# A change to a kernel

A Trainium2 kernel in raw Bass. Each change is traced through the code before it is run; then its result is given, and at the end why.

## The inputs

From the reference program:

~~~python
kernel_name = 'mk_metaformer_d1_conv_nchw512_r2_cfd832'
~~~

The reference program's inputs, by name, type and shape:

~~~text
x: float32 [128, 256, 9, 9]
L0_conv_alpha: float32 [1]
L0_conv_sa_key_w: float32 [256, 1, 3, 3]
L0_conv_sa_key_bn: float32 [4, 256]
L0_conv_sa_att_w1: float32 [256, 16, 1, 1]
L0_conv_sa_att_bn: float32 [4, 256]
L0_conv_sa_att_w2: float32 [32, 8, 1, 1]
L0_conv_sa_att_b2: float32 [32]
L0_conv_se_key_w: float32 [81, 1, 9]
L0_conv_se_key_b: float32 [81]
L0_conv_se_att_w1: float32 [81, 162]
L0_conv_se_att_bn: float32 [4, 81]
L0_conv_se_att_w2: float32 [9, 81]
L0_conv_se_att_b2: float32 [9]
L0_conv_se_val_w: float32 [256, 1, 3, 3]
L0_conv_se_val_b: float32 [256]
L0_ffn_Wr: float32 [8, 256]
L0_ffn_br: float32 [8]
L0_ffn_W1: float32 [8, 256, 512]
L0_ffn_b1: float32 [8, 512]
L0_ffn_W2: float32 [8, 512, 256]
L0_ffn_b2: float32 [8, 256]
~~~

## The kernel

This version passes the check below. Parts that the changes do not touch are left out, as marked.

~~~python
import concourse.bass as bass
from concourse import mybir
from contextlib import ExitStack
BS, C, H, W = 128, 256, 9, 9
HW = H * W
HALVES = C // 128
PIX = 3
PIX_TURNS = HW // PIX
D = 9
EXPERTS, HID = 8, 512
BN_EPS, LN_C_EPS, LN_T_EPS = 1e-5, 1e-6, 1e-5
G = 4
GROUPS = BS // G
PAIRS = GROUPS // 2
TOK = G * HW
SUBS = 3
ROWS = SUBS * 128
TURNS = BS * HW // ROWS
KB = HID // 128
QUAD = 4
QUADS = C // QUAD
DEPTH = 4
CHUNK = 32
AUX = 4624
TAP_ROWS = 64 + 11
PIECE = 512
PIECES = EXPERTS * 4
WSCALE = 64.0
SLOTS = 256
REGION = BS * HW + SLOTS
MOST = (2 * BS * HW + EXPERTS * (SLOTS - 1)) // SLOTS
TILES = MOST + MOST % 2
BAND0, BAND1 = 132, 160
ZLEN = 264
BAND1_START = 96
CREDIT = 2
CREDITED = """k1_c k1_ev tr_c xt_c xb_c v_c ks_c pt_c e_c x1_c fin_c gel_c cv_p mb_p tq_p st_v0 st_v1
              st_v2 st_v3 lg_p raw_p msk_c t_c band_p w2_p xft_c lgr_c rl_p sent0 sent1 sent2 yst0 yst1 yo_c
              back_p""".split()
def metaformer_kernel(nc, x, taps, tap_bn, tap_rows, toeplitz_mask, ident, band_masks, rot_masks, zstrings,
                      key_bias, se_w1, se_bn, se_w2, sa_w1, sa_bn, sa_w2, sa_b2, alpha, router, router_bias,
                      lower, before, region_start, turn, ffn_w, ffn_b1, ffn_b2, out):
    fp32, fp16, bf16 = mybir.dt.float32, mybir.dt.float16, mybir.dt.bfloat16
    ALU, ACT, AX = mybir.AluOpType, mybir.ActivationFunctionType, mybir.AxisListType
    ctx = ExitStack()
    with ctx:
        def sb(name, shape, dt=fp32):
            return ctx.enter_context(nc.sbuf_tensor(name, shape, dt))
        def sem(name):
            return ctx.enter_context(nc.semaphore(name))
        def dram(name, shape):
            return nc.dram_tensor(name, shape, fp32, kind="Internal").ap()
# ... lines 53 to 56 left out
        ident_s = sb("ident_s", [128, 128])
# ... lines 58 to 80 left out
        def take(parts, *dims):
            n = 1
            for d in dims:
                n *= d
            a = pool_[0:parts, cursor[0]:cursor[0] + n]
            cursor[0] += n
            assert cursor[0] <= C * HW
            names = "abcde"[:len(dims)]
            if len(dims) > 1:
                a = a.rearrange(f"p ({' '.join(names)}) -> p {' '.join(names)}",
                                **{m: d for m, d in zip(names, dims)})
            return a
        aux = sb("aux", [128, AUX])
        aux_at = [0]
        def take_aux(parts, *dims, dt=fp32):
            n = 1
            for d in dims:
                n *= d
            words = n if dt != fp16 else n // 2
            a = aux[0:parts, aux_at[0]:aux_at[0] + words]
            aux_at[0] += words
            assert aux_at[0] <= AUX
            a = a if dt == fp32 else a.bitcast(dt)
            names = "abcde"[:len(dims)]
            if len(dims) > 1:
                a = a.rearrange(f"p ({' '.join(names)}) -> p {' '.join(names)}",
                                **{m: d for m, d in zip(names, dims)})
            return a
# ... lines 109 to 113 left out
        ps = ctx.enter_context(nc.psum_tensor("ps", [128, 8, 512], fp32))
# ... lines 115 to 147 left out
        cursor[0] = 0
        w_s = take(128, PIECES * PIECE).bitcast(fp16).rearrange("p (s n) -> p s n", s=2)
        b2_s = take(128, EXPERTS * C)
        stage_at = cursor[0]
        rin_s = take(128, 2, 2, C)
        yo_s = take(128, 2, 2, C)
        stage_s = pool_[:, stage_at:stage_at + 3 * PIECE].rearrange("p (a n) -> p a n", a=3)
        i32, u32 = mybir.dt.int32, mybir.dt.uint32
        pos_s = sb("pos_s", [128, TURNS * 6])
        wt_s = sb("wt_s", [128, TURNS * 6])
        idx_s = sb("idx_s", [128, SUBS, 6], u32)
        base_s = sb("base_s", [128, EXPERTS])
        til_s = sb("til_s", [128, 4, EXPERTS])
        tili_s = sb("tili_s", [128, 2, EXPERTS], i32)
        tabi_s = sb("tabi_s", [1, 2, TILES], i32)
        aux_at[0] = 0
        xf_s = take_aux(128, 3, SUBS, C)
        xs_s = [take_aux(128, HALVES, ROWS) for _ in range(2)]
        xs_at = stage_at + 3 * PIECE
        xs_s.append(pool_[:, xs_at:xs_at + HALVES * ROWS].rearrange("p (h t) -> p h t", h=HALVES))
        bs_s = take_aux(128, 3, SUBS, 10)
        pr_s = take_aux(128, SUBS, 4, EXPERTS)
        cmp_s = take_aux(128, SUBS, EXPERTS, 2, EXPERTS)
        hot_s = take_aux(128, SUBS, 3, EXPERTS)
        tot_s = take_aux(128, EXPERTS)
        at_s = take_aux(128, SUBS, EXPERTS)
        pick_s = take_aux(128, 4, 3, EXPERTS)
        aux_at[0] = 3 * SUBS * C
        tab_s = take_aux(1, 4, TILES)
        tcmp_s = take_aux(1, 2, TILES, EXPERTS)
        zero_s = take_aux(128, 2, C)
        aux_at[0] = 0
        xh_s = take_aux(128, 2, 2, HALVES * SLOTS, dt=fp16)
        hf_s = take_aux(128, KB * SLOTS)
        hh_s = take_aux(128, 2, 2, KB, SLOTS, dt=fp16)
        step_s = take_aux(128, 2, TURNS * 6)
        aux_at[0] = 0
        got_s = take_aux(128, 2, 6, C)
        mix_s = take_aux(128, SUBS, C)
        names = """tapc_c settle_g settle_v settle_p var_c root_c win_out w_in x_in0 x_in1 bn_c norm xn_out
                   k1_out0 k1_outm k1_out1 u_in0 u_in1 xp_c xb_c tr_c xt_c k1_c k1_ev tab_in mask_in tab_c xq_c rk_in0
                   rk_in1 mb_p mb_e0 mb_e1 tq_p pt_c cv_p v_c ks_c r1_c st_v0 st_v1 st_v2 st_v3 ch_d ch_g kq_in0
                   kq_in1 c_in0 c_in1 v_in0 v_in1 t_c se1_p a_c lg_p lgs_c ex_c ar_c arx_c raw_p msk_c sa1_p a2_c
                   l2_p l2m_c e_c band_p x1_c phase_a wst_in0 wst_in1 wst_in2 whi_c wlo_c b2_in rm_p rw_c xs_c
                   t1_p rl_p lgr_c var2_c ln_c rstd_c nmr_c probs_c ex2_c tot_c tri_p xft_c idx_c sent0 sent1
                   sent2 scat0 scat1 scat2 ends_c base_c pad_out tab_r rin0 rin1 tt_p xhi_c xlo_c h_p gel_c hhi_c
                   hlo_c w2_p yo_c yst0 yst1 idx2_c gat0 gat1 mx0_c mix_c back_p fin_c out_s""".split()
        S = {n: sem(n) for n in names}
        def by_pixel(buf):
            return buf[:, :].rearrange("b (c p) -> b p c", p=HW)
        x1_s = big[:, :].rearrange("p (h t) -> p h t", h=HALVES)
        W_IN = 16 * 19
        block = ctx.enter_context(nc.Block())
        @block.sync
        def _(sp):
            half = C * HW // 2
            for h in range(HALVES):
                sp.dma_start(big[:, h * half:(h + 1) * half], x[:, h * half:(h + 1) * half]).then_inc(S[f"x_in{h}"], 16)
            n = 0
            for dst, src in ((ident_s[:, :], ident), (band_s[:, :], band_masks), (rot_s[:, :], rot_masks),
                             (alpha_s[:, 0:1], alpha), (se_w1_s[:, :, :], se_w1), (se_w2_s[:, :], se_w2),
                             (se_bn_s[:, :], se_bn), (sa_w1_s[:, :, :, :], sa_w1), (sa_w2_s[:, :, :], sa_w2),
# ... lines 210 to 219 left out
            def load_bands(i, par):
                sp.wait_ge(S["k1_c"], i - 1 + CREDIT)
                src = u_d[bass.ds(i * PIX, PIX), :, :].rearrange("t c j -> c t j")
                sp.dma_start(u_s[:, par], src).then_inc(S[f"u_in{par}"], 16)
# ... lines 224 to 250 left out
            sp.wait_ge(S["k1_out1"], 16 * (QUADS // DEPTH))
            def load_pair(i, first=False):
                for par in range(2):
                    g = i * 2 + par
# ... lines 255 to 262 left out
                    for dst, src, come in ((kc_s, ks_d, "c_in"), (xc_s, xn_d, "c_in"), (kr_s, k1_d, "rk_in"),
                                           (xr_s, x, "rk_in")):
                        for h in range(HALVES):
                            sp.dma_start(dst[:, par, h],
                                         src[rows, h * 128 * HW:(h + 1) * 128 * HW]
                                         .rearrange("b (c p) -> c b p", p=HW)).then_inc(S[f"{come}{par}"], 16)
            load_pair(0, first=True)
            with sp.Fori(1, PAIRS) as i:
                load_pair(i)
            sp.wait_ge(S["x1_c"], GROUPS + CREDIT)
            sp.dma_start(b2_s, bass.AP(ffn_b2.tensor, 0, [[0, 128], [1, EXPERTS * C]])).then_inc(S["b2_in"], 16)
            def load_piece(n, slot):
                if not isinstance(n, int) or n >= 3:
                    sp.wait_ge(S["wlo_c"], n - 2)
                sp.dma_start(stage_s[:, slot:slot + 1, :],
                             ffn_w[bass.ds(n, 1), :, :].rearrange("n p c -> p n c")).then_inc(S[f"wst_in{slot}"], 16)
# ... lines 279 to 283 left out
            for n in range(TURNS, PIECES):
                load_piece(n, n % 3)
            sp.wait_ge(S["ends_c"], 1)
            for e in range(EXPERTS):
                first_free = sp.value_load(tili_s[0:1, 1, e:e + 1], min_val=e * REGION,
                                           max_val=(e + 1) * REGION - SLOTS)
                sp.dma_start(rows_d[bass.ds(first_free, SLOTS), :].rearrange("(s q) c -> q s c", q=128),
                             zero_s[:, :, :]).then_inc(S["pad_out"], 16)
            sp.dma_start(rows_d[EXPERTS * REGION:, :].rearrange("(s q) c -> q s c", q=128),
                         zero_s[:, :, :]).then_inc(S["pad_out"], 16)
            sp.wait_ge(S["pad_out"], 16 * (EXPERTS + 1))
            for k in range(3):
                sp.wait_ge(S[f"scat{k}"], 96 * (TURNS // 3))
            sp.wait_ge(S["base_c"], 1)
            sp.wait_ge(S["wlo_c"], PIECES)
            def load_rows(t, par):
                row = sp.value_load(tabi_s[0:1, 0, bass.ds(t, 1)], min_val=0, max_val=EXPERTS * REGION)
                sp.dma_start(rin_s[:, par], rows_d[bass.ds(row, SLOTS), :]
                             .rearrange("(s q) c -> q s c", q=128)).then_inc(S[f"rin{par}"], 16)
            def store_rows(t, par):
                sp.dma_start(y_d[bass.ds(t * SLOTS, SLOTS), :].rearrange("(s q) c -> q s c", q=128),
                             yo_s[:, par]).then_inc(S[f"yst{par}"], 16)
            load_rows(0, 0)
            load_rows(1, 1)
            for t in range(2):
                sp.wait_ge(S["tt_p"], t + 1)
                load_rows(t + 2, t)
            with sp.Fori(1, TILES // 2 - 1) as i:
                for par in range(2):
                    t = i * 2 + par
                    sp.wait_ge(S["tt_p"], t + 1)
                    load_rows(t + 2, par)
                    sp.wait_ge(S["yo_c"], t - 1 + CREDIT)
                    store_rows(t - 2, par)
            for t in range(TILES - 4, TILES):
                sp.wait_ge(S["yo_c"], t + 1 + CREDIT)
                store_rows(t, t % 2)
            for g in range(GROUPS):
                turns = -(-(g + 1) * TOK // ROWS)
                sp.wait_ge(S["fin_c"], turns + CREDIT)
                for h in range(HALVES):
                    sp.dma_start(out[g * G:(g + 1) * G, h * 128 * HW:(h + 1) * 128 * HW]
                                 .rearrange("b (c p) -> c b p", p=HW),
                                 x1_s[:, h, g * TOK:(g + 1) * TOK]
                                 .rearrange("c (b p) -> c b p", p=HW)).then_inc(S["out_s"], 16)
            sp.wait_ge(S["out_s"], 16 * HALVES * GROUPS)
        @block.tensor
        def _(pe):
            pe.wait_ge(S["w_in"], W_IN)
            def turn_pixels(i, par):
                pe.wait_ge(S["xp_c"], i + 1)
                pe.wait_ge(S["xt_c"], i - 1 + CREDIT)
                for k in range(PIX):
                    for h in range(HALVES):
                        at = (k % 2) * C + h * 128
                        last = nc.tensor.matmul(ps[:, 2 * par + k // 2, at:at + 128], xp_s[:, par, k, h * 128:(h + 1) * 128],
                                                ident_s[:, :], start=True, stop=True)
                last.then_inc(S["tr_c"], 1)
            def convolve_pixels(i, par, come):
                pe.wait_ge(S[f"u_in{par}"], 16 * come)
                pe.wait_ge(S["xt_c"], i + 1 + CREDIT)
                pe.wait_ge(S["k1_ev"], i - 1 + CREDIT)
                for k in range(PIX):
                    b, at = 4 + 2 * par + k // 2, (k % 2) * C
                    nc.tensor.matmul(ps[:, b, at:at + 132], xt_s[:, par, k, 0:128], u_s[:, par, k, 4:136],
                                     start=True, stop=False, skip_group_check=True)
                    last = nc.tensor.matmul(ps[:, b, at + 124:at + 256], xt_s[:, par, k, 128:256],
                                            u_s[:, par, k, 0:132], start=False, stop=True, skip_group_check=True)
                last.then_inc(S["k1_c"], 1)
# ... lines 353 to 360 left out
            def turn_quad(q, par):
                pe.wait_ge(S["xq_c"], q + 1)
                pe.wait_ge(S["pt_c"], q - 1 + CREDIT)
                for c in range(QUAD):
                    last = nc.tensor.matmul(ps[0:HW, 4 + par, c * BS:(c + 1) * BS], xq_s[:, par, c, :],
                                            ident_s[:, :], start=True, stop=True)
                last.then_inc(S["tq_p"], 1)
# ... lines 368 to 403 left out
            last.then_inc(S["rm_p"], 1)
            def keys(g, par, i, first=False):
                pe.wait_ge(S[f"kq_in{par}"], 32 * (i + 1))
                if not first:
                    pe.wait_ge(S["a_c"], 2 * g)
                for n in range(2):
                    for k in range(2):
                        last = nc.tensor.matmul(ps[0:HW, n, :], se_w1_s[:, k, :],
                                                kq_s[:, par, k, 2 * n:2 * n + 2, :].rearrange("p b j -> p (b j)"),
                                                start=k == 0, stop=k == 1)
                    last.then_inc(S["se1_p"], 1)
            def spatial_1(g, par, i):
                pe.wait_ge(S[f"c_in{par}"], 64 * (i + 1))
                pe.wait_ge(S["e_c"], g + CREDIT)
                for h in range(HALVES):
                    nc.tensor.matmul(ps[:, 2 + h, 0:TOK], sa_w1_s[:, h, 0, :],
                                     kc_s[:, par, h, :, :].rearrange("p b n -> p (b n)"), start=True, stop=False)
                    nc.tensor.matmul(ps[:, 2 + h, 0:TOK], sa_w1_s[:, h, 1, :],
                                     xc_s[:, par, h, :, :].rearrange("p b n -> p (b n)"),
                                     start=False, stop=True).then_inc(S["sa1_p"], 1)
            def spatial_2(g):
                for h in range(HALVES):
                    pe.wait_ge(S["a2_c"], g * 2 + h + 1)
                    nc.tensor.matmul(ps[:, 2 + h, 0:TOK], sa_w2_s[:, h, :], a2_s[:, h, :],
                                     start=True, stop=True).then_inc(S["l2_p"], 1)
            def tap_logits(g, par):
                pe.wait_ge(S["a_c"], 2 * g + 2)
                pe.wait_ge(S["a2_c"], 2 * g + 1)
                for j in range(G * 2):
                    last = nc.tensor.matmul(ps[:, 2, TOK + j * D:TOK + (j + 1) * D],
                                            a_s[:, par, j // 2, (j % 2) * 128:(j % 2 + 1) * 128],
                                            se_w2_s[:, :], start=True, stop=True)
                last.then_inc(S["lg_p"], 1)
            def unmasked(g, par, i):
                pe.wait_ge(S["arx_c"], i)
                for n in range(2):
                    pe.wait_ge(S["msk_c"], 2 * g - 1 + n + CREDIT)
                    for b in range(2):
                        for h in range(HALVES):
                            last = nc.tensor.transpose(ps[:, 5 - n, b * C + h * 128:b * C + (h + 1) * 128],
                                                       arx_s[:, par * 8 + (2 * n + b) * 2 + h, :], ident_s[:, :])
                    last.then_inc(S["raw_p"], 1)
            def band(g, par, i):
# ... lines 447 to 460 left out
                last.then_inc(S["band_p"], 1)
            def pe_turn(i, first=False, front=True, back=True, late=True):
                if front:
                    keys(2 * i, 0, i, first)
# ... lines 465 to 489 left out
            def token_rows(r, slot):
                pe.wait_ge(S["xs_c"], r + 1)
                if not isinstance(r, int) or r > 2:
                    pe.wait_ge(S["xft_c"], r - 2 + CREDIT)
                for s in range(SUBS):
                    for h in range(HALVES):
                        last = nc.tensor.transpose(
                            ps[:, 2 * slot + s // 2, (s % 2) * C + h * 128:(s % 2) * C + (h + 1) * 128],
                            xs_s[slot][:, h, s * 128:(s + 1) * 128], ident_s[:, :])
                last.then_inc(S["t1_p"], 1)
            def token_logits(r, slot):
                pe.wait_ge(S["lgr_c"], r + CREDIT)
                for s in range(SUBS):
                    for h in range(HALVES):
                        last = nc.tensor.matmul(ps[:, 6, s * EXPERTS:(s + 1) * EXPERTS],
                                                xs_s[slot][:, h, s * 128:(s + 1) * 128], router_s[:, h, :],
                                                start=h == 0, stop=h == 1)
                last.then_inc(S["rl_p"], 1)
            def places(r):
                pe.wait_ge(S["tot_c"], r + 1)
                nc.tensor.matmul(ps[:, 7, 0:EXPERTS], before_s[:, :], tot_s[:, :], start=True, stop=True)
                nc.tensor.matmul(ps[:, 7, EXPERTS:2 * EXPERTS], ones_s[:, :], tot_s[:, :],
                                 start=True, stop=True).then_inc(S["tri_p"], 1)
            token_rows(0, 0)
            token_rows(1, 1)
            token_logits(0, 0)
            with pe.Fori(0, TURNS // 3 - 1) as i:
                for k in range(3):
                    token_rows(i * 3 + k + 2, (k + 2) % 3)
                    token_logits(i * 3 + k + 1, (k + 1) % 3)
                    places(i * 3 + k)
            for r in range(TURNS - 3, TURNS):
                if r + 2 < TURNS:
                    token_rows(r + 2, (r + 2) % 3)
                if r + 1 < TURNS:
                    token_logits(r + 1, (r + 1) % 3)
                places(r)
            def turn_rows(t, par, come, first=False):
                pe.wait_ge(S[f"rin{par}"], 16 * come)
                if not first:
                    pe.wait_ge(S["xlo_c"], t - 1)
                for h in range(HALVES):
                    for s in range(2):
                        last = nc.tensor.transpose(ps[:, par, h * SLOTS + s * 128:h * SLOTS + (s + 1) * 128],
                                                   rin_s[:, par, s, h * 128:(h + 1) * 128], ident_s[:, :])
                last.then_inc(S["tt_p"], 1)
            def up(t, par, first=False):
                e = pe.value_load(tabi_s[0:1, 1, bass.ds(t, 1)], min_val=0, max_val=EXPERTS - 1)
                pe.wait_ge(S["xlo_c"], t + 1)
                if not first:
                    pe.wait_ge(S["gel_c"], 4 * (t - 1) + CREDIT)
                pe.sem_inc(S["settle_p"], 1)
                for j in range(KB):
                    o = ps[:, 2 + 2 * par + j // 2, (j % 2) * SLOTS:(j % 2 + 1) * SLOTS]
                    n = 0
                    for k in range(HALVES):
                        for a, b in ((0, 0), (0, 1), (1, 0)):
                            last = nc.tensor.matmul(o, w_s[:, a, bass.ds(e * (4 * PIECE) + (k * HID + j * 128), 128)],
                                                    xh_s[:, par, b, k * SLOTS:(k + 1) * SLOTS],
                                                    start=n == 0, stop=n == 5)
                            n += 1
                    last.then_inc(S["h_p"], 1)
            def down(t, par):
                e = pe.value_load(tabi_s[0:1, 1, bass.ds(t, 1)], min_val=0, max_val=EXPERTS - 1)
                pe.wait_ge(S["hlo_c"], t + 1)
                pe.wait_ge(S["yo_c"], t - 1 + CREDIT)
                for s in range(2):
                    n = 0
                    for j in range(KB):
                        for a, b in ((0, 0), (0, 1), (1, 0)):
                            last = nc.tensor.matmul(ps[:, 6 + par, s * C:(s + 1) * C],
                                                    hh_s[:, par, a, j, s * 128:(s + 1) * 128],
                                                    w_s[:, b, bass.ds(e * (4 * PIECE) + (2 * PIECE + j * C), C)],
                                                    start=n == 0, stop=n == 11)
                            n += 1
                last.then_inc(S["w2_p"], 1)
            pe.wait_ge(S["tab_r"], 1)
            pe.wait_ge(S["wlo_c"], PIECES)
            turn_rows(0, 0, 1, first=True)
            turn_rows(1, 1, 1, first=True)
            up(0, 0, first=True)
            with pe.Fori(0, TILES // 2 - 1) as i:
                for k in range(2):
                    t = i * 2 + 1 + k
                    turn_rows(t + 1, k, i + 2)
                    up(t, 1 - k)
                    down(t - 1, k)
            up(TILES - 1, 1)
            down(TILES - 2, 0)
            down(TILES - 1, 1)
            with pe.Fori(0, TURNS) as g:
                pe.wait_ge(S["mix_c"], g + 1)
                pe.wait_ge(S["fin_c"], g + CREDIT)
                for h in range(HALVES):
                    for s in range(SUBS):
                        last = nc.tensor.transpose(ps[:, h, s * 128:(s + 1) * 128], mix_s[:, s, h * 128:(h + 1) * 128],
                                                   ident_s[0:128, 0:128])
                last.then_inc(S["back_p"], 1)
        @block.vector
        def _(dve):
            done = {"before": 0, "links": 0, "roots": 0}
            def start(ins):
                done["links"] += 1
                ins.then_inc(S["ch_d"], 1)
            def settled():
                dve.wait_ge(S["ch_d"], done["before"] + done["links"])
            def link(ins):
                start(ins)
                settled()
            def inverse_root(var, eps, scale, dst):
                nc.vector.tensor_scalar(dst, var, scale, eps, ALU.mult, ALU.add).then_inc(S["var_c"], 1)
                done["roots"] += 1
                dve.wait_ge(S["root_c"], done["roots"])
                link(nc.vector.reciprocal(dst, dst))
            early, unroll = 60, 15
            def pixel_statistics(first, pixels, run, chans, part):
                with dve.Fori(0, pixels // run) as i:
                    for k in range(run):
                        at = bass.ds(i * run + (first + k), 1)
                        ins = nc.vector.bn_stats(bn_s[:, at, part:part + 2, :].rearrange("p n e s -> p (n e s)"),
                                                 by_pixel(big)[:, at, chans].rearrange("p n c -> p (n c)"))
                    ins.then_inc(S["bn_c"], 1)
# ... lines 612 to 632 left out
            def xn_back(i, par):
                dve.wait_ge(S["xp_c"], i + 1)
                dve.sem_inc(S["settle_v"], 1)
                nc.vector.tensor_copy(by_pixel(big)[:, bass.ds(i * PIX, PIX), :], xp_s[:, par]).then_inc(S["xb_c"], 1)
            def k1_out(i, par):
                dve.wait_ge(S["k1_c"], i + 1 + CREDIT)
                for k in range(0, PIX, 2):
                    n = min(2, PIX - k)
                    ins = nc.vector.tensor_tensor(by_pixel(pool_)[:, bass.ds(i * PIX + k, n), :],
                                                  ps[:, 4 + 2 * par + k // 2, 0:n * C].rearrange("p (k c) -> p k c", k=n),
                                                  kb_s[:, bass.ds(i * PIX + k, n)].unsqueeze(2).to_broadcast([128, n, C]),
                                                  ALU.add)
                ins.then_inc(S["k1_ev"], 1)
# ... lines 646 to 718 left out
            def mask_bands(g):
                for n in range(2):
                    dve.wait_ge(S["raw_p"], g * 2 + n + 1 + CREDIT)
                    raw = ps[:, 5 - n, :].rearrange("p (b c) -> p b c", b=2)
                    nc.vector.tensor_tensor(a0_s[:, 2 * n:2 * n + 2, :], raw[:, :, 0:BAND0],
                                            band_s[:, 0:BAND0].unsqueeze(1).to_broadcast([128, 2, BAND0]), ALU.mult)
                    nc.vector.tensor_tensor(a1_s[:, 2 * n:2 * n + 2, :], raw[:, :, BAND1_START:C],
                                            band_s[:, BAND0:].unsqueeze(1).to_broadcast([128, 2, BAND1]),
                                            ALU.mult).then_inc(S["msk_c"], 1)
            def x1_rows(g):
                return x1_s[:, :, bass.ds(g * TOK, TOK)]
            def without_band(g, par):
                dve.wait_ge(S["e_c"], g + 1 + CREDIT)
                sm, e3 = sm_s[:, par], e_s[:, par].rearrange("p h b n -> p (h b) n")
                nc.vector.reciprocal(sm[:, 0, :], sm[:, 3, :])
                link(nc.vector.tensor_tensor(e3, e3, xc_s[:, par].rearrange("p h b n -> p (h b) n"), ALU.mult))
                link(nc.vector.tensor_tensor(e3, e3, sm[:, 0, :].unsqueeze(2).to_broadcast([128, HALVES * G, HW]),
                                             ALU.mult))
                link(nc.vector.tensor_tensor(e3, e3, kc_s[:, par].rearrange("p h b n -> p (h b) n"), ALU.add))
                dve.wait_ge(S["r1_c"], g + 1)
                nc.vector.scalar_tensor_tensor(x1_rows(g), e_s[:, par].rearrange("p h b n -> p h (b n)"),
                                               alpha_s[:, 1:2], kr_s[:, par].rearrange("p h b n -> p h (b n)"),
                                               ALU.mult, ALU.add).then_inc(S["t_c"], 1)
            def add_band(g):
                dve.wait_ge(S["band_p"], g + 1 + CREDIT)
                dve.wait_ge(S["t_c"], g + 1 + CREDIT)
                rows = x1_rows(g)
                nc.vector.tensor_tensor(rows, rows, ps[:, 6:8, 0:TOK], ALU.add).then_inc(S["x1_c"], 1)
            wide = [128, G * 4, D]
            def tap_maximum(i):
                link(nc.vector.reduce_max(st_s[:, 0, :], lg_s, axis=AX.X))
                nc.vector.tensor_tensor(lg_s, lg_s, st_s[:, 0, :].unsqueeze(2).to_broadcast(wide),
                                        ALU.subtract).then_inc(S["lgs_c"], 1)
# ... lines 752 to 804 left out
            def low_piece(n, slot):
                dve.wait_ge(S["whi_c"], n + 1)
                cols = bass.ds(n * PIECE, PIECE)
                nc.vector.scalar_tensor_tensor(w_s[:, 1, cols], stage_s[:, slot], WSCALE, w_s[:, 0, cols],
                                               ALU.mult, ALU.subtract).then_inc(S["wlo_c"], 1)
            def row_part(slot, s):
                return nc.vector.bn_stats(bs_s[:, slot, s, 0:6],
                                          ps[:, 2 * slot + s // 2, (s % 2) * C:(s % 2 + 1) * C])
            def row_total(slot):
                bs = bs_s[:, slot]
                dve.sem_inc(S["settle_v"], 1)
                for s in range(SUBS):
                    ins = nc.vector.bn_aggr(bs[:, s, 6:8], bs[:, s, 0:6])
                link(ins)
                nc.vector.tensor_scalar(bs[:, :, 8:9], bs[:, :, 7:8], LN_T_EPS, None, ALU.add).then_inc(S["var2_c"], 1)
            def row_offset(r, slot):
                bs = bs_s[:, slot]
                dve.wait_ge(S["rstd_c"], r + 1)
                nc.vector.scalar_tensor_tensor(bs[:, :, 9:10], bs[:, :, 6:7], -1.0, bs[:, :, 8:9],
                                               ALU.mult, ALU.mult).then_inc(S["nmr_c"], 1)
# ... lines 825 to 909 left out
            nc.vector.memset(zero_s[:, :, :], 0.0)
            nc.vector.tensor_copy(tili_s[:, 1, :], base_s[:, :]).then_inc(S["ends_c"], 1)
            for n in range(TURNS, PIECES):
                low_piece(n, n % 3)
# ... lines 914 to 931 left out
            link(nc.vector.reduce_sum(tab_s[:, 1, :], tcmp_s[:, 1], axis=AX.X))
            nc.vector.tensor_scalar(tab_s[:, 2, :], tab_s[:, 0, :], float(EXPERTS), float(SLOTS), ALU.is_lt, ALU.mult)
            link(nc.vector.tensor_tensor(tab_s[:, 1, :], turn_s[:, :], tab_s[:, 1, :], ALU.subtract))
            link(nc.vector.tensor_tensor(tab_s[:, 1, :], tab_s[:, 1, :], tab_s[:, 2, :], ALU.mult))
            link(nc.vector.scalar_tensor_tensor(tab_s[:, 2, :], tab_s[:, 0, :], float(REGION), tab_s[:, 1, :],
                                                ALU.mult, ALU.add))
            link(nc.vector.tensor_scalar(tab_s[:, 3, :], tab_s[:, 0, :], float(EXPERTS - 1), None, ALU.min))
            link(nc.vector.tensor_copy(tabi_s[:, 0, :], tab_s[:, 2, :]))
            nc.vector.tensor_copy(tabi_s[:, 1, :], tab_s[:, 3, :]).then_inc(S["base_c"], 1)
            for k in range(3):
                dve.wait_ge(S[f"scat{k}"], 96 * (TURNS // 3))
            dve.wait_ge(S["pad_out"], 16 * (EXPERTS + 1))
            dve.wait_ge(S["b2_in"], 16)
            dve.sem_inc(S["tab_r"], 1)
            def split_rows(t, par):
                dve.wait_ge(S["xhi_c"], t + 1)
                nc.vector.tensor_tensor(xh_s[:, par, 1, :], ps[:, par, :], xh_s[:, par, 0, :],
                                        ALU.subtract).then_inc(S["xlo_c"], 1)
            def split_hidden(t, par):
                dve.wait_ge(S["gel_c"], 4 * (t + 1) + CREDIT)
                hi, lo = (hh_s[:, par, k].rearrange("p j n -> p (j n)") for k in range(2))
                nc.vector.tensor_copy(hi, hf_s).then_inc(S["hhi_c"], 1)
                dve.wait_ge(S["hhi_c"], t + 1)
                nc.vector.tensor_tensor(lo, hf_s, hi, ALU.subtract).then_inc(S["hlo_c"], 1)
            def scaled_rows(t, par, k):
                e = dve.value_load(tabi_s[0:1, 1, bass.ds(t, 1)], min_val=0, max_val=EXPERTS - 1)
                dve.wait_ge(S["w2_p"], t + 1 + CREDIT)
                dve.wait_ge(S[f"yst{par}"], 16 * k + CREDIT)
                nc.vector.scalar_tensor_tensor(yo_s[:, par], ps[:, 6 + par, :].rearrange("p (s c) -> p s c", s=2),
                                               1.0 / WSCALE, b2_s[:, bass.ds(e * C, C)].unsqueeze(1)
                                               .to_broadcast([128, 2, C]), ALU.mult, ALU.add).then_inc(S["yo_c"], 1)
            split_rows(0, 0)
            split_rows(1, 1)
            pos, new, other = pos_s[:, :], step_s[:, 0, :], step_s[:, 1, :]
            link(nc.vector.tensor_scalar(new, pos, delta[:, 0:1], None, ALU.add))
            for e in range(1, EXPERTS):
                link(nc.vector.tensor_scalar(other, pos, float(e * REGION), cnt[:, e:e + 1], ALU.is_ge, ALU.mult))
                link(nc.vector.tensor_tensor(new, new, other, ALU.add))
            link(nc.vector.tensor_copy(pos, new))
            with dve.Fori(0, TILES // 2 - 1) as i:
                for k in range(2):
                    t = i * 2 + 1 + k
                    split_hidden(t - 1, k)
                    dve.wait_ge(S["h_p"], 4 * t)
                    split_rows(t + 1, k)
                    scaled_rows(t - 1, k, i)
            for t in range(TILES - 2, TILES):
                split_hidden(t, t % 2)
                scaled_rows(t, t % 2, t // 2)
            def ask(g, par):
                dve.sem_inc(S["settle_v"], 1)
                nc.vector.tensor_copy(idx_s[:, par, :], pos_s[:, bass.ds(g * 6, 6)]).then_inc(S["idx2_c"], 1)
            def combine(g, par, come):
                dve.wait_ge(S[f"gat{par}"], 96 * come)
                dve.wait_ge(S["back_p"], g + CREDIT)
                dve.sem_inc(S["settle_v"], 1)
                w0, w1 = (wt_s[:, bass.ds(g * 6 + 3 * k, 3)].unsqueeze(2).to_broadcast([128, SUBS, C]) for k in range(2))
                nc.vector.tensor_tensor(mix_s[:, :, :], got_s[:, par, 0:3, :], w0, ALU.mult).then_inc(S["mx0_c"], 1)
                nc.vector.tensor_tensor(got_s[:, par, 3:6, :], got_s[:, par, 3:6, :], w1, ALU.mult).then_inc(S["mx0_c"], 1)
                dve.wait_ge(S["mx0_c"], 2 * g + 2)
                nc.vector.tensor_tensor(mix_s[:, :, :], mix_s[:, :, :], got_s[:, par, 3:6, :],
                                        ALU.add).then_inc(S["mix_c"], 1)
                dve.wait_ge(S["mix_c"], g + 1)
            def finish(g):
                x1 = x1_s[:, :, bass.ds(g * ROWS, ROWS)]
                dve.wait_ge(S["back_p"], g + 1 + CREDIT)
                nc.vector.tensor_tensor(x1, x1, ps[:, 0:2, 0:ROWS], ALU.add).then_inc(S["fin_c"], 1)
# ... lines 999 to 1011 left out
        def _(act):
            act.wait_ge(S["var_c"], 1)
            nc.scalar.activation(stats[:, 1, :], stats[:, 1, :], ACT.Sqrt).then_inc(S["root_c"], 1)
            def normalise(i, par):
                act.wait_ge(S["tr_c"], i - 1 + CREDIT)
                act.wait_ge(S["xb_c"], i - 1 + CREDIT)
                for k in range(PIX):
                    at = bass.ds(i * PIX + k, 1)
                    ins = nc.scalar.activation(xp_s[:, par, k:k + 1, :], by_pixel(big)[:, at, :], ACT.Identity,
                                               bias=stats[:, 2, at], scale=stats[:, 1, at])
                ins.then_inc(S["xp_c"], 1)
            def transposed(i, par):
                act.wait_ge(S["tr_c"], i + 1 + CREDIT)
                act.wait_ge(S["k1_c"], i - 1 + CREDIT)
                nc.scalar.activation(xt_s[:, par].rearrange("p k c -> p (k c)"),
                                     ps[:, 2 * par:2 * par + 2, :].rearrange("p b n -> p (b n)")[:, 0:PIX * C],
                                     ACT.Copy).then_inc(S["xt_c"], 1)
            act.wait_ge(S["norm"], 1)
            normalise(0, 0)
# ... lines 1031 to 1045 left out
            with act.Fori(0, C // CHUNK) as i:
                for n in range(0, 9, 2):
# ... lines 1048 to 1051 left out
                    nc.scalar.activation(m_s[:, :, :, n * 9:(n + 1) * 9].rearrange("p c v m -> p m v c"),
                                         flat.rearrange("p (m v c) -> p m v c", m=9, v=2), ACT.Copy).then_inc(S["mb_e0"], 1)
                for k in range(CHUNK // QUAD):
                    q, par = i * (CHUNK // QUAD) + k, k % DEPTH
# ... lines 1056 to 1059 left out
                    nc.scalar.activation(v_s[:, par].rearrange("p (k c) n -> p k c n", k=2), cv[:, :, :, 0, :],
                                         ACT.Copy).then_inc(S["v_c"], 1)
                    nc.scalar.activation(ks_s[:, par].rearrange("p (k c) n -> p k c n", k=2), cv[:, :, :, 1, :],
                                         ACT.Relu).then_inc(S["ks_c"], 1)
            act.wait_ge(S["phase_a"], 1)
            def residues(i):
                act.wait_ge(S["ar_c"], i + 1)
                act.wait_ge(S["raw_p"], 4 * i + CREDIT)
                nc.scalar.activation(arx_s.rearrange("p j (t n) -> p j t n", n=16),
                                     ar_s.unsqueeze(2).to_broadcast([128, G * 4, 8, 16]),
                                     ACT.Copy).then_inc(S["arx_c"], 1)
            def attentions(i, first=False):
                for par in range(2):
                    g = i * 2 + par
# ... lines 1074 to 1101 left out
            def tokens(r, slot):
                if not isinstance(r, int) or r > 2:
                    act.wait_ge(S["rl_p"], r - 2 + CREDIT)
                nc.scalar.activation(xs_s[slot], x1_s[:, :, bass.ds(r * ROWS, ROWS)], ACT.Copy).then_inc(S["xs_c"], 1)
            def deviations(r, slot):
                v = bs_s[:, slot, :, 8:9]
                act.wait_ge(S["var2_c"], r + 1)
                nc.scalar.activation(v, v, ACT.Ln).then_inc(S["ln_c"], 1)
                act.wait_ge(S["ln_c"], r + 1)
                nc.scalar.activation(v, v, ACT.Exp, scale=-0.5).then_inc(S["rstd_c"], 1)
            def rows(r, i, slot):
                act.wait_ge(S["nmr_c"], r + 1)
                act.wait_ge(S[f"sent{slot}"], i + CREDIT)
                for s in range(SUBS):
                    ins = nc.scalar.activation(xf_s[:, slot, s, :], ps[:, 2 * slot + s // 2, (s % 2) * C:(s % 2 + 1) * C],
                                               ACT.Identity, bias=bs_s[:, slot, s, 9:10], scale=bs_s[:, slot, s, 8:9])
                ins.then_inc(S["xft_c"], 1)
            def high_piece(n, slot, come):
                act.wait_ge(S[f"wst_in{slot}"], 16 * come)
                nc.scalar.activation(w_s[:, 0, bass.ds(n * PIECE, PIECE)], stage_s[:, slot], ACT.Copy,
                                     scale=WSCALE).then_inc(S["whi_c"], 1)
            def act_turn(r, i, slot, ahead=2):
                if ahead > 1:
                    tokens(r + 2, (slot + 2) % 3)
                high_piece(r, slot, i + 1)
                act.wait_ge(S["probs_c"], r + 1)
                nc.scalar.activation(pr_s[:, :, 2, :], pr_s[:, :, 1, :], ACT.Exp).then_inc(S["ex2_c"], 1)
                if ahead:
                    deviations(r + 1, (slot + 1) % 3)
                    rows(r + 1, i + (slot + 1) // 3, (slot + 1) % 3)
            tokens(0, 0)
            tokens(1, 1)
            deviations(0, 0)
            rows(0, 0, 0)
            with act.Fori(0, TURNS // 3 - 1) as i:
                for k in range(3):
                    act_turn(i * 3 + k, i, k)
            for r in range(TURNS - 3, TURNS):
                act_turn(r, r // 3, r % 3, ahead=TURNS - 1 - r)
            for n in range(TURNS, PIECES):
                high_piece(n, n % 3, n // 3 + 1)
            act.wait_ge(S["tab_r"], 1)
            def high_rows(t, par, first=False):
                act.wait_ge(S["tt_p"], t + 1)
                if not first:
                    act.wait_ge(S["h_p"], 4 * (t - 1))
                nc.scalar.activation(xh_s[:, par, 0, :], ps[:, par, :], ACT.Copy).then_inc(S["xhi_c"], 1)
            def gelu(t, par, first=False):
                e = act.value_load(tabi_s[0:1, 1, bass.ds(t, 1)], min_val=0, max_val=EXPERTS - 1)
                if not first:
                    act.wait_ge(S["hlo_c"], t)
                for j in range(KB):
                    act.wait_ge(S["h_p"], 4 * t + j // 2 * 2 + 2)
                    nc.scalar.activation(hf_s[:, j * SLOTS:(j + 1) * SLOTS],
                                         ps[:, 2 + 2 * par + j // 2, (j % 2) * SLOTS:(j % 2 + 1) * SLOTS], ACT.Gelu,
                                         bias=b1_s[:, bass.ds(e * KB + j, 1)], scale=1.0 / WSCALE).then_inc(S["gel_c"], 1)
            high_rows(0, 0, first=True)
            high_rows(1, 1, first=True)
            gelu(0, 0, first=True)
            with act.Fori(0, TILES // 2 - 1) as i:
                for k in range(2):
                    t = i * 2 + 1 + k
                    high_rows(t + 1, k)
                    gelu(t, 1 - k)
            gelu(TILES - 1, 1)
        @block.gpsimd
        def _(pool):
            for n in CREDITED:
                pool.sem_inc(S[n], CREDIT)
            pool.wait_ge(S["w_in"], W_IN)
            def settle():
                pool.sem_inc(S["settle_g"], 1)
            pool.wait_ge(S["tab_c"], 1)
            with pool.Fori(0, QUADS // 2) as i:
                for par in range(2):
                    q = i * 2 + par
# ... lines 1178 to 1181 left out
            pool.wait_ge(S["phase_a"], 1)
            with pool.Fori(0, PAIRS) as i:
                for par in range(2):
                    g = i * 2 + par
# ... lines 1186 to 1196 left out
            def scatter(r, i, slot, relay=True):
                pool.wait_ge(S["xft_c"], r + 1 + CREDIT)
                pool.wait_ge(S["idx_c"], r + 1)
                settle()
                for k in range(6):
                    nc.gpsimd.indirect_dma_start(
                        out=rows_d[:, :], out_offset=bass.IndirectOffsetOnAxis(ap=idx_s[:, slot, k:k + 1], axis=0),
                        in_=xf_s[:, slot, k % 3, :], in_offset=None).then_inc(S[f"scat{slot}"], 16)
                if relay:
                    before, come = (slot + 2) % 3, (i + 1 if slot else i)
                    pool.wait_ge(S[f"scat{before}"], 96 * come)
                    pool.sem_inc(S[f"sent{before}"], 1)
            for r in range(3):
# ... lines 1210 to 1213 left out
            for par in range(2):
                pool.wait_ge(S[f"yst{par}"], 16 * (TILES // 2) + CREDIT)
            pool.wait_ge(S["w2_p"], TILES + CREDIT)
            def gather(r, par):
                pool.wait_ge(S["idx2_c"], r + 1)
                settle()
                for k in range(6):
                    nc.gpsimd.indirect_dma_start(
                        out=got_s[:, par, k, :], out_offset=None, in_=y_d[:, :],
                        in_offset=bass.IndirectOffsetOnAxis(ap=idx_s[:, par, k:k + 1], axis=0))\
                      .then_inc(S[f"gat{par}"], 16)
# ... lines 1225 to 1228 left out
def _shape_constants(np):
# ... lines 1230 to 1251 left out
    before = (r[:, None] < r[None]).astype(np.float32)
    region = np.tile(np.arange(EXPERTS, dtype=np.float32) * REGION, (128, 1))
    tiles = np.arange(TILES, dtype=np.float32)[None]
    lower = np.tile(np.tril(np.ones((EXPERTS, EXPERTS)), -1).reshape(1, -1), (128, 1))
    f = np.float32
    return toep, np.concatenate([band0, band1], 1).astype(f), rot.astype(f), rows, lower.astype(f), before, region, tiles
def kernel(**inputs):
# ... lines 1259 to 1263 left out
    toep, bands, rot, rows, lower, before, region, tiles = _shape_constants(np)
# ... lines 1265 to 1284 left out
    def halves(a):
        return np.ascontiguousarray(a.reshape(HALVES, 128, -1).transpose(1, 0, 2))
# ... lines 1287 to 1305 left out
    for name, a in arrays.items():
        a = np.ascontiguousarray(a)
        feeds[f"in_{name}"] = a
        args.append(nc.dram_tensor(f"in_{name}", a.shape, mb.dt.from_np(a.dtype), kind="ExternalInput").ap())
    args.append(nc.dram_tensor("out_0", (BS, C * HW), mb.dt.float32, kind="ExternalOutput").ap())
# ... lines 1311 to 1314 left out
~~~

## The check

Each version is built for the chip and then run in the instruction-level simulator with its race detector on. The run must end, and the outputs must be finite and agree with the reference within bounds. A version can fail by a data race, a semaphore race, a deadlock, NaN or inf, wrong values, a read of memory that it has not written, or a refusal by the build. The simulator fills memory that was never written with NaN and refuses most reads of bytes that still belong to an earlier tile.

## Change 1, to the kernel above

~~~diff
--- before.py
+++ after.py
@@ -160,6 +160,7 @@
         til_s = sb("til_s", [128, 4, EXPERTS])
         tili_s = sb("tili_s", [128, 2, EXPERTS], i32)
         tabi_s = sb("tabi_s", [1, 2, TILES], i32)
+        xr_pair = sb("xr_pair", [128, 2, 2, 2 * C], fp16)
         aux_at[0] = 0
         xf_s = take_aux(128, 3, SUBS, C)
         xs_s = [take_aux(128, HALVES, ROWS) for _ in range(2)]
@@ -190,7 +191,7 @@
                    kq_in1 c_in0 c_in1 v_in0 v_in1 t_c se1_p a_c lg_p lgs_c ex_c ar_c arx_c raw_p msk_c sa1_p a2_c
                    l2_p l2m_c e_c band_p x1_c phase_a wst_in0 wst_in1 wst_in2 whi_c wlo_c b2_in rm_p rw_c xs_c
                    t1_p rl_p lgr_c var2_c ln_c rstd_c nmr_c probs_c ex2_c tot_c tri_p xft_c idx_c sent0 sent1
-                   sent2 scat0 scat1 scat2 ends_c base_c pad_out tab_r rin0 rin1 tt_p xhi_c xlo_c h_p gel_c hhi_c
+                   sent2 scat0 scat1 scat2 ends_c base_c pad_out tab_r rin0 rin1 xb_in0 xb_in1 settle_s xhi_c xlo_c h_p gel_c hhi_c
                    hlo_c w2_p yo_c yst0 yst1 idx2_c gat0 gat1 mx0_c mix_c back_p fin_c out_s""".split()
         S = {n: sem(n) for n in names}
         def by_pixel(buf):
@@ -303,19 +304,39 @@
             def store_rows(t, par):
                 sp.dma_start(y_d[bass.ds(t * SLOTS, SLOTS), :].rearrange("(s q) c -> q s c", q=128),
                              yo_s[:, par]).then_inc(S[f"yst{par}"], 16)
-            load_rows(0, 0)
-            load_rows(1, 1)
+            def turn_rows(t, par):
+                sp.wait_ge(S["xlo_c"], t + 1)
+                sp.sem_inc(S["settle_s"], 1)
+                if not isinstance(t, int) or t >= 2:
+                    sp.wait_ge(S["h_p"], 4 * (t - 1))
+                sp.sem_inc(S["settle_s"], 1)
+                for s in range(2):
+                    sp.dma_start_transpose(
+                        xh_s[:, par].rearrange("p a (h t) -> p (a h) t", h=HALVES)[:, :, s * 128:(s + 1) * 128],
+                        xr_pair[:, par, s, :]).then_inc(S[f"xb_in{par}"], 16)
             for t in range(2):
-                sp.wait_ge(S["tt_p"], t + 1)
+                load_rows(t, t)
+            for t in range(2):
+                turn_rows(t, t)
                 load_rows(t + 2, t)
-            with sp.Fori(1, TILES // 2 - 1) as i:
+            for t in range(2, 4):
+                turn_rows(t, t % 2)
+                load_rows(t + 2, t % 2)
+                if t == 3:
+                    sp.wait_ge(S["yo_c"], 1 + CREDIT)
+                    store_rows(0, 0)
+            with sp.Fori(2, TILES // 2 - 1) as i:
                 for par in range(2):
                     t = i * 2 + par
-                    sp.wait_ge(S["tt_p"], t + 1)
+                    turn_rows(t, par)
                     load_rows(t + 2, par)
-                    sp.wait_ge(S["yo_c"], t - 1 + CREDIT)
-                    store_rows(t - 2, par)
-            for t in range(TILES - 4, TILES):
+                    sp.wait_ge(S["yo_c"], t - 2 + CREDIT)
+                    store_rows(t - 3, 1 - par)
+            for t in range(TILES - 2, TILES):
+                turn_rows(t, t % 2)
+                sp.wait_ge(S["yo_c"], t - 2 + CREDIT)
+                store_rows(t - 3, 1 - t % 2)
+            for t in range(TILES - 3, TILES):
                 sp.wait_ge(S["yo_c"], t + 1 + CREDIT)
                 store_rows(t, t % 2)
             for g in range(GROUPS):
@@ -524,18 +545,9 @@
                 if r + 1 < TURNS:
                     token_logits(r + 1, (r + 1) % 3)
                 places(r)
-            def turn_rows(t, par, come, first=False):
-                pe.wait_ge(S[f"rin{par}"], 16 * come)
-                if not first:
-                    pe.wait_ge(S["xlo_c"], t - 1)
-                for h in range(HALVES):
-                    for s in range(2):
-                        last = nc.tensor.transpose(ps[:, par, h * SLOTS + s * 128:h * SLOTS + (s + 1) * 128],
-                                                   rin_s[:, par, s, h * 128:(h + 1) * 128], ident_s[:, :])
-                last.then_inc(S["tt_p"], 1)
-            def up(t, par, first=False):
+            def up(t, par, come, first=False):
                 e = pe.value_load(tabi_s[0:1, 1, bass.ds(t, 1)], min_val=0, max_val=EXPERTS - 1)
-                pe.wait_ge(S["xlo_c"], t + 1)
+                pe.wait_ge(S[f"xb_in{par}"], 32 * come)
                 if not first:
                     pe.wait_ge(S["gel_c"], 4 * (t - 1) + CREDIT)
                 pe.sem_inc(S["settle_p"], 1)
@@ -565,16 +577,14 @@
                 last.then_inc(S["w2_p"], 1)
             pe.wait_ge(S["tab_r"], 1)
             pe.wait_ge(S["wlo_c"], PIECES)
-            turn_rows(0, 0, 1, first=True)
-            turn_rows(1, 1, 1, first=True)
-            up(0, 0, first=True)
+            pe.wait_ge(S["base_c"], 1)
+            up(0, 0, 1, first=True)
             with pe.Fori(0, TILES // 2 - 1) as i:
                 for k in range(2):
                     t = i * 2 + 1 + k
-                    turn_rows(t + 1, k, i + 2)
-                    up(t, 1 - k)
+                    up(t, 1 - k, i + 1 + k)
                     down(t - 1, k)
-            up(TILES - 1, 1)
+            up(TILES - 1, 1, TILES // 2)
             down(TILES - 2, 0)
             down(TILES - 1, 1)
             with pe.Fori(0, TURNS) as g:
@@ -945,7 +955,7 @@
             dve.sem_inc(S["tab_r"], 1)
             def split_rows(t, par):
                 dve.wait_ge(S["xhi_c"], t + 1)
-                nc.vector.tensor_tensor(xh_s[:, par, 1, :], ps[:, par, :], xh_s[:, par, 0, :],
+                nc.vector.tensor_tensor(xr_pair[:, par, :, C:2 * C], rin_s[:, par], xr_pair[:, par, :, 0:C],
                                         ALU.subtract).then_inc(S["xlo_c"], 1)
             def split_hidden(t, par):
                 dve.wait_ge(S["gel_c"], 4 * (t + 1) + CREDIT)
@@ -971,9 +981,8 @@
             with dve.Fori(0, TILES // 2 - 1) as i:
                 for k in range(2):
                     t = i * 2 + 1 + k
+                    split_rows(t + 1, k)
                     split_hidden(t - 1, k)
-                    dve.wait_ge(S["h_p"], 4 * t)
-                    split_rows(t + 1, k)
                     scaled_rows(t - 1, k, i)
             for t in range(TILES - 2, TILES):
                 split_hidden(t, t % 2)
@@ -1141,11 +1150,11 @@
             for n in range(TURNS, PIECES):
                 high_piece(n, n % 3, n // 3 + 1)
             act.wait_ge(S["tab_r"], 1)
-            def high_rows(t, par, first=False):
-                act.wait_ge(S["tt_p"], t + 1)
-                if not first:
-                    act.wait_ge(S["h_p"], 4 * (t - 1))
-                nc.scalar.activation(xh_s[:, par, 0, :], ps[:, par, :], ACT.Copy).then_inc(S["xhi_c"], 1)
+            def high_rows(t, par, come):
+                act.wait_ge(S[f"rin{par}"], 16 * come)
+                if not isinstance(come, int) or come > 1:
+                    act.wait_ge(S[f"xb_in{par}"], 32 * (come - 1))
+                nc.scalar.activation(xr_pair[:, par, :, 0:C], rin_s[:, par], ACT.Copy).then_inc(S["xhi_c"], 1)
             def gelu(t, par, first=False):
                 e = act.value_load(tabi_s[0:1, 1, bass.ds(t, 1)], min_val=0, max_val=EXPERTS - 1)
                 if not first:
@@ -1155,13 +1164,13 @@
                     nc.scalar.activation(hf_s[:, j * SLOTS:(j + 1) * SLOTS],
                                          ps[:, 2 + 2 * par + j // 2, (j % 2) * SLOTS:(j % 2 + 1) * SLOTS], ACT.Gelu,
                                          bias=b1_s[:, bass.ds(e * KB + j, 1)], scale=1.0 / WSCALE).then_inc(S["gel_c"], 1)
-            high_rows(0, 0, first=True)
-            high_rows(1, 1, first=True)
+            high_rows(0, 0, 1)
+            high_rows(1, 1, 1)
             gelu(0, 0, first=True)
             with act.Fori(0, TILES // 2 - 1) as i:
                 for k in range(2):
                     t = i * 2 + 1 + k
-                    high_rows(t + 1, k)
+                    high_rows(t + 1, k, i + 2)
                     gelu(t, 1 - k)
             gelu(TILES - 1, 1)
         @block.gpsimd
~~~

### Trace

1. Hunks in order.
 - `xr_pair` is a new SBUF tensor, [128, 2, 2, 512] fp16, 4096 bytes per partition.
 - `names` loses `tt_p` and gains `xb_in0`, `xb_in1`, `settle_s`.
 - sync: new `turn_rows` with two `dma_start_transpose` from `xr_pair` into `xh_s`; loads and stores are rescheduled, with stores lagging by three tiles.
 - tensor: its `turn_rows` (PSUM banks 0 and 1) goes; `up` waits `xb_in{par}` at 32*come; a wait on `base_c` is added.
 - vector: `split_rows` writes `xr_pair` columns C:2C from `rin_s`, runs ahead of `split_hidden`, and its `h_p` wait goes.
 - scalar: `high_rows` reads `rin_s`, writes `xr_pair` columns 0:C, and waits on `rin` and `xb_in`.

2. Sizes. BS*HW = 10368, so TURNS = 27; MOST = 22776 // 256 = 88, so TILES = 88. The added SBUF is 4096 bytes. `big` and `pool_` appear to take 82944 bytes each and `aux` 18496, but lines 58 to 80 hold other allocations, so the total cannot be formed. The net semaphore growth is two; the printed list is below the 256 on the core, of which some are reserved.

3. Does the transpose put each element where `up` reads it? The source `xr_pair[:, par, s, :]` is [128 tokens, 512], with column a*256 + h*128 + c. The destination view "p a (h t) -> p (a h) t", cut to 128 tokens, is [128, 4, 128]. A block-wise transpose gives destination [c, 2a+h, t] = source [t, (2a+h)*128 + c]. The removed code put token s*128+t of channel half h at h*SLOTS + s*128 + t, the same place. The values agree: hi is fp16 of the row, lo is the fp32 row minus hi.

4. Is the operand legal? The Trainium skill's page on DMA asks for a HWDGE issuer, an SBUF destination, 2-byte elements, a partition dimension that is a multiple of 16 and 32-byte alignment. The issuer is SP, the dtype fp16, there are 128 rows, and offsets step by 256 or 512 bytes from the start of `aux`. The later dimensions stay inside the partition row. Whether the builder takes the three-dimensional output form is not settled by a printed line, but the shape is the natural one for 512 columns.

5. Do two transposes in flight corrupt each other? The same page's warning concerns different descriptor streams. All printed transposes issue from SP, and the gpsimd indirect DMAs carry no transpose. They share `xb_in{par}`, yet both waiters ask for the full 32 of a turn, so a partial sum from one DMA cannot satisfy them.

6. Who fills `xr_pair` before the DMA reads it? `high_rows(0, 0, 1)` waits `rin0` 16 and writes both row groups, columns 0:256. `split_rows(0, 0)` waits `xhi_c` 1 and writes columns 256:512. SP waits `xlo_c` 1. All 512 columns are written and ordered.

7. Is `xr_pair` overwritten early? `high_rows(2)` has come = 2 and waits `xb_in0` 32, which is both transposes of tile 0. In the middle, t+1 = 42 (i = 20, k = 0) has come = 22 and waits 672 = 32*21. The last, tile 87, has come = 44 and waits 43*32. The vector lo write follows through `xhi_c`, which covers the removed vector-side guard.

8. Is `xh_s` overwritten while `up` reads it? `turn_rows(t)` waits `h_p` 4*(t-1): tile 2 waits 4, tile 3 waits 8, tile 87 waits 344, which is exactly `up(t-2)` done. For tiles 0 and 1 the old owner of those aux words is `xf_s`. `xlo_c` comes after `tab_r`, which follows all `scat` waits, so that region is free. Later `got_s` reuses it after `w2_p` reaches 88.

9. Reuse of `rin_s`: `load_rows(t + 2, par)` follows `xlo_c >= t+1`, after both readers. The first load still follows `wlo_c` PIECES, so the staging overlay is closed. Loads are 0 and 1; 2 and 3; 4 and 5; then 6 to 87 from the loop t = 4..85. Each tile comes once.

10. `up` counts: t = 1 has k = 0, par 1, come 1; t = 2 has par 0, come 2; t = 86 has i = 42, k = 1, come 44; t = 87 has par 1, come 44. All match. The next increments on a parity need `up(t)` done through `h_p`, so a later turn cannot meet an older wait.

11. `tabi_s` on PE: `tab_r` is a sequencer increment and is not a completion of the copy. Formerly `rin` and `xlo_c` supplied some of that order. The new `pe.wait_ge(S["base_c"], 1)` stands before `up(0)`. ACT reaches `gelu` only after `rin`, which SP issued after `base_c`.

12. Does the lost `h_p` wait on vector expose `hh_s`? `split_hidden(t-1)` overwrites what `down(t-3)` read. `scaled_rows(t-2)`, one trip earlier, has already waited for `w2_p` past that. PSUM banks 2 to 5 keep their `gel_c` guard; banks 0 and 1 merely lose a user. The first `up` follows ACT's and DVE's last router reads through `xhi_c`, `xlo_c` and `xb_in`.

13. Deadlock, first trips. `up(0)` needs `turn_rows(0)`, which needs `split_rows(0)`; this is available. `high_rows(2)` follows `gelu(0)`; `split_rows(2)` then frees `turn_rows(2)`. At trip 3, `scaled_rows(2, 0, 1)` needs store 0, issued after `turn_rows(3)`, which needs `xlo_c` 4 (trip 2) and `h_p` 8, from `up(1)`. None of these depends on trip 3's result.

14. Deadlock, middle and tail. In trip t, `scaled_rows(t-1)` needs store t-3. SP issues it after `turn_rows(t)`, needing `split_rows(t)` (trip t-1), `up(t-2)`, and `yo_c` t-2, from trip t-2. ACT's `gelu(t)` needs `split_hidden(t-1)`; the vector engine places `split_rows(t+1)` before that, but its feeder `high_rows(t+1)` also precedes `gelu(t)`. The tail stores 83, 84, then 85 to 87, with parities 1, 0, 1, 0, 1. `scaled_rows(86, 0, 43)` needs 44 minus 1 even stores, the last being 84, freed by `yo_c` 85. Each parity reaches 44 stores, as gpsimd expects.

15. Engine rules. `split_rows` has two SBUF inputs both starting at partition 0, so the Trainium skill's hang condition for inputs in different quadrants is not met. The [128, 2, 256] shapes agree in both new instructions.

16. Weighing. No printed line leaves a race, a stale semaphore or a cycle. The riskiest access is the transpose's write into `xh_s`, closed by `sp.wait_ge(S["h_p"], 4 * (t - 1))` and `32 * come` in `up`. What remains open is the unprinted SBUF sum and the builder's view of the transpose operand. The forecast is a pass.

Verdict before the run: it passes the check (chance of passing: 80 in 100).

### Result

The version passed the check. It also gave the right result on a Trainium2 chip.

## Why change 1 passed

A near version failed with a data race:

~~~text
RaceCondition: Single-core race (core 0)
READ(tabi_s) without proper synchronization with prior op WRITE(tabi_s) which is DVE instruction #2234, but this READ is only synchronized with DVE instructions through #2233.
Prior Instruction I-4434 : DVE TensorCopy wait:S[ch_d]>=915 out=[dt.int32@tabi_s_set+88:[[176, 1], [1, 88]]] in=[dt.float32@aux_set+2568:[[4624, 1], [1, 88]]]  update:S[base_c]++1
Current Instruction I-1584 :  PE TensorLoad wait:S[wlo_c]>=32 out=[R[PE_tmp_load_tabi_s_1583]] in=[dt.int32@tabi_s_set+88:[[176, 1], [1, 1]]] 
~~~

From that version to this one:

~~~diff
--- before.py
+++ after.py
@@ -192,5 +192,5 @@
                    l2_p l2m_c e_c band_p x1_c phase_a wst_in0 wst_in1 wst_in2 whi_c wlo_c b2_in rm_p rw_c xs_c
                    t1_p rl_p lgr_c var2_c ln_c rstd_c nmr_c probs_c ex2_c tot_c tri_p xft_c idx_c sent0 sent1
-                   sent2 scat0 scat1 scat2 ends_c base_c pad_out tab_r rin0 rin1 xb_in0 xb_in1 xhi_c xlo_c h_p gel_c hhi_c
+                   sent2 scat0 scat1 scat2 ends_c base_c pad_out tab_r rin0 rin1 xb_in0 xb_in1 settle_s xhi_c xlo_c h_p gel_c hhi_c
                    hlo_c w2_p yo_c yst0 yst1 idx2_c gat0 gat1 mx0_c mix_c back_p fin_c out_s""".split()
         S = {n: sem(n) for n in names}
@@ -307,6 +307,8 @@
             def turn_rows(t, par):
                 sp.wait_ge(S["xlo_c"], t + 1)
+                sp.sem_inc(S["settle_s"], 1)
                 if not isinstance(t, int) or t >= 2:
                     sp.wait_ge(S["h_p"], 4 * (t - 1))
+                sp.sem_inc(S["settle_s"], 1)
                 for s in range(2):
                     sp.dma_start_transpose(
@@ -576,4 +578,5 @@
             pe.wait_ge(S["tab_r"], 1)
             pe.wait_ge(S["wlo_c"], PIECES)
+            pe.wait_ge(S["base_c"], 1)
             up(0, 0, 1, first=True)
             with pe.Fori(0, TILES // 2 - 1) as i:
~~~

The change most easily breaks on the PE queue. The removed PE `turn_rows` waited on `rin{par}`, and SP issued those loads after `sp.wait_ge(S["base_c"], 1)`. That ordered the PE's `value_load(tabi_s...)` after the table copy.

Without that block, `up(0, 0, 1, first=True)` loads its expert number first and waits on `xb_in0` only afterwards. The waits left ahead of it, `tab_r` and `wlo_c`, do not cover the copy. `tab_r` is raised by `dve.sem_inc(S["tab_r"], 1)`, not by the copy itself. The Trainium skill's PSUM page says that an increment on a trailing sequencer instruction such as a nop is no completion signal; the page attaches it to the producing instruction or puts it on a drain.

The near version's message shows this. The `PE TensorLoad` waiting `wlo_c>=32` reads `tabi_s` ordered only through DVE #2233, while I-4434 (#2234) writes it and updates `base_c`. The added `pe.wait_ge(S["base_c"], 1)` waits on that update. The near version also lacks the two `settle_s` increments; the message does not concern them.

The data path holds too. `turn_rows` waits on `xlo_c` and `h_p`, `up` waits for the full `32 * come`, and `high_rows` waits `32 * (come - 1)` before rewriting `xr_pair`.

The trace in hindsight. The forecast was right. Step 11 decided it: it noted that `tab_r` is no completion of the copy and named the `base_c` wait, which the near version's race confirms. Recounted: 88 tiles, 672 for tile 42, 344 for tile 87, 43 even stores before `scaled_rows(86, 0, 43)`; all agree.

Steps 2 and 4 left the SBUF total and the builder's view of the transpose operand open; the pass settles that the build accepts both, and the chip run gave the right result. Step 12's remark on the last router reads rests partly on vector-engine lines that are left out. The semaphore `settle_s` was listed, but its two increments were not examined.

To carry over. When a block of work moves off an engine, list what its removed waits also ordered for later reads there, such as register loads of an index table. Check that some wait still covers the producing instruction's completion, directly or through another engine's wait (as `rin` does for ACT here), since a separate sequencer increment with no wait on the write or drain before it does not prove the write finished.
